# A change to a kernel

A Trainium2 kernel in raw Bass. Each change is traced through the code before it is run; then its result is given, and at the end why.

## The inputs

From the reference program:

~~~python
kernel_name = 'mk_vit_tower_d2_tok_img512_r4_e273f9'
~~~

The reference program's inputs, by name, type and shape:

~~~text
x: float32 [128, 2, 104, 104]
L0_tok_gamma: float32 [10, 104, 104]
L0_tok_beta: float32 [10, 104, 104]
L0_tok_W: float32 [128, 10, 8, 8]
L0_tok_b: float32 [128]
L0_attn_positions: float32 [256, 128]
L0_attn_scales: float32 [256]
L0_attn_values: float32 [256, 128]
L0_attn_W_out: float32 [128, 128]
L0_attn_b_out: float32 [128]
L0_ffn_weight: float32 [128, 128]
L1_ffn_router_w: float32 [64, 128]
L1_ffn_bias: float32 [64]
L1_ffn_shared_w_gate: float32 [2, 64, 128]
L1_ffn_shared_w_up: float32 [2, 64, 128]
L1_ffn_shared_w_down: float32 [2, 128, 64]
L1_ffn_w_gate: float32 [64, 64, 128]
L1_ffn_w_up: float32 [64, 64, 128]
L1_ffn_w_down: float32 [64, 128, 64]
~~~

## The kernel

This version passes the check below. Parts that the changes do not touch are left out, as marked.

~~~python
from contextlib import ExitStack
import concourse.bass as bass
from concourse import mybir
ALU = mybir.AluOpType
ACT = mybir.ActivationFunctionType
AX = mybir.AxisListType
F32 = mybir.dt.float32
BF16 = mybir.dt.bfloat16
I32 = mybir.dt.int32
U32 = mybir.dt.uint32
RMAX = bass.bass_isa.ReduceOp.max
B, CH, S, PATCH, HP = 128, 2, 104, 8, 4
NI = S // PATCH
T = NI * NI
D = 128
# ... lines 16 to 18 left out
TG = 4
# ... lines 20 to 51 left out
def after(eng, sem, value):
    if not isinstance(value, int) or value > 0:
        eng.wait_ge(sem, value)
# ... lines 55 to 96 left out
    def do(i, u):
        third, m = (u - late) % 3, (u - late) // 3
        c = 2 * m + (third == 2)
        for kind, lag, fn in parts:
            if kind == 'b':
                g = period * i + (u - lag)
                if not isinstance(g, int) or 0 <= g < nb:
                    fn(g, (u - lag) % 2, 3 * i + (u - lag) // 2)
            elif third != 1:
                g = 4 * i + (c - lag)
                if not isinstance(g, int) or r_first <= g < r_stop:
                    fn(g, (c - lag) % 4, i + (c - lag) // 4)
    longest = max([lag for kind, lag, fn in parts if kind == 'r'])
    stretch(eng, begin, end, place_of(max(r_first + longest, 4 + longest), late), min(nb, place_of(r_stop, late)),
            period, do)
def halves(fn):
    return lambda g, slot, rnd: fn(g, slot % 2, 2 * rnd + slot // 2)
def tiles_of(g, total=T):
    return min(TG, total - TG * g) if isinstance(g, int) else TG
def build(nc, io):
    def dram(name, shape):
        return nc.dram_tensor(name, shape, F32, kind="Internal").ap()
    h1d = dram("h1d", (B, T, D))
    h3d = dram("h3d", (N, D))
    h4d = dram("h4d", (N, D))
    ytk = dram("ytk", (128 * (NY + SPILL_Y), D))
    gbd = nc.dram_tensor("gbd", (18, T * D), BF16, kind="Internal").ap()
    xed = dram("xed", (ZR + 128 * (1 + SPILL_X), XW))
    out = io["out"].rearrange("b t d -> (b t) d")
    with ExitStack() as ctx:
        def sb(name, shape, dt=F32, c=ctx):
            return c.enter_context(nc.sbuf_tensor(name, shape, dt))
        def sem(name):
            return ctx.enter_context(nc.semaphore(name))
        bank = [ctx.enter_context(nc.psum_tensor(f"bank{i}", [128, 512], F32)) for i in range(4)]
        wide = [ctx.enter_context(nc.psum_tensor(f"wide{i}", [128, 1024], F32)) for i in range(2)]
        ident = sb("ident", [128, 128])
        identb = sb("identb", [128, 128], BF16)
        ones = sb("ones", [128, 128])
        onesb = sb("onesb", [128, 128], BF16)
        before = sb("before", [128, 128])
        beforeb = sb("beforeb", [128, 128], BF16)
        eps_ln = sb("eps_ln", [128, 1])
        tenth = sb("tenth", [128, 1])
        wq = sb("wq", [128, 128], BF16)
        fscale = sb("fscale", [128, 4])
        mur = sb("mur", [128, B, 2, 2])
        front(nc, io, sb, bank, wide, dict(
            ident=ident, identb=identb, ones=ones, onesb=onesb, before=before, beforeb=beforeb,
            eps_ln=eps_ln, tenth=tenth, wq=wq, fscale=fscale, mur=mur), h1d, gbd, ytk)
        back(nc, io, sb, sem, bank, wide, dict(
            ident=ident, identb=identb, ones=ones, onesb=onesb, before=before, beforeb=beforeb,
            wq=wq, fscale=fscale, mur=mur, eps_ln=eps_ln), h1d, h3d, h4d, xed, ytk, out)
def front(nc, io, sb0, bank, wide, c, h1d, gbd, ytk):
    used = []
    def sem(name):
        used.append(nc.alloc_semaphore(name=name))
        return used[-1]
    with ExitStack() as ctx:
        def sb(name, shape, dt=F32):
            return sb0(name, shape, dt, ctx)
        ident, ones, onesb = c["ident"], c["ones"], c["onesb"]
        H = sb("H", [128, T * D])
        img = H[:, 0:CH * S * S].rearrange("p (c r w) -> p c r w", c=CH, r=S)
        tok = H[:, :].rearrange("p (t d) -> p t d", d=D)
        w5 = sb("w5", [128, NCTX, D])
        gam = sb("gam", [128, T, NCTX])
        bet = sb("bet", [128, T, NCTX])
        tokb = sb("tokb", [1, D])
        post = sb("post", [128, NN])
        possq = sb("possq", [128, NN])
        psqr = sb("psqr", [1, NN])
        psq_parts = sb("psq_parts", [1, 3, NN], BF16)
        psq3 = sb("psq3", [3, NN], BF16)
        valt = sb("valt", [128, NN])
        wot = sb("wot", [128, D])
        bout = sb("bout", [1, D])
        v2 = sb("v2", [128, 2, D])
        scb = sb("scb", [128, NN])
        wffn = sb("wffn", [128, D])
# ... lines 177 to 182 stand in the diff
        mstdT = sb("mstdT", [18, 128], BF16)
        eps_tok = sb("eps_tok", [128, 1])
        tiny = sb("tiny", [128, 1])
        gbs = sb("gbs", [128, 2, 2, D])
        gparts = sb("gparts", [128, 2, 6, D], BF16)
        xs = sb("xs", [128, 2, TG, NCTX, 128])
        weff = sb("weff", [128, 2, TG, NCTX, 128])
        gbx = sb("gbx", [18, 2, TG * D], BF16)
        bst = sb("bst", [128, TG, 6])
        mv = sb("mv", [128, 2, TG, 2])
        std = sb("std", [128, 2, TG])
        rs0 = sb("rs0", [128, 2, TG])
        vr = sb("vr", [128, TG])
        xsq = sb("xsq", [128, 2, TG])
        xh = sb("xh", [128, 2, TG, D])
        xT = sb("xT", [128, TG, D])
        big = sb("big", [128, 6 * TG * NN])
        d2, lnr, rr = (big[:, i * TG * NN:(i + 1) * TG * NN].rearrange("p (j n) -> p j n", j=TG) for i in range(3))
        lg = big[:, 3 * TG * NN:5 * TG * NN].rearrange("p (s j n) -> p s j n", s=2, j=TG)
        mn = sb("mn", [128, 2, TG])
        zz = sb("zz", [128, 2, TG])
        rz = sb("rz", [128, TG])
        eT = big[:, 5 * TG * NN:6 * TG * NN].rearrange("p (j d) -> p j d", d=128)
        bst1 = sb("bst1", [128, TG, 6])
        mvs = sb("mvs", [128, TG, 2])
        mv1 = sb("mv1", [128, T, 2])
        hmax = sb("hmax", [128, T])
        hmin = sb("hmin", [128, T])
        hstd = sb("hstd", [128, T])
        am = sb("am", [128, 8])
        am2 = sb("am2", [128, 2])
        qtmp = sb("qtmp", [128, D])
        qm = sb("qm", [128, D])
        zeros = sb("zeros", [128, 384])
        ytz = ytk[0:128 * NY, :].rearrange("(p n) d -> p (n d)", p=128)
        s_img = [sem(f"s_img{i}") for i in range(4)]
        s_zero = sem("s_zero")
        yt_zero = sem("yt_zero")
        s_w = sem("s_w")
        s_first = sem("s_first")
        s_gpart = sem("s_gpart")
        s_pq = sem("s_pq")
        s_const = sem("s_const")
        s_fix = sem("s_fix")
        s_vc = sem("s_vc")
        s_sq = sem("s_sq")
        s_sh = sem("s_sh")
        s_var = sem("s_var")
        s_mstd = sem("s_mstd")
        s_mT = sem("s_mT")
        s_gb = sem("s_gb")
        s_gbs = sem("s_gbs")
        s_gbo = sem("s_gbo")
        s_psq = sem("s_psq")
# ... lines 237 to 242 stand in the diff
                sp.dma_start(H[:, i * w:(i + 1) * w], io["ximg"][:, i * w:(i + 1) * w]).then_inc(s_img[i], 16)
            image(0)
            for dst, src in ((w5, "w5"), (gam, "gam"), (bet, "bet")):
                sp.dma_start(dst[:, :, :], io[src]).then_inc(s_first, 16)
            sp.dma_start(tokb[:, :], io["tokb"]).then_inc(s_first, 16)
            for i in range(1, 4):
                image(i)
            for dst, src in ((post, "post"), (valt, "valt"), (wot, "wot"), (bout, "bout"), (wffn, "wffn")):
                sp.dma_start(dst[:, :], io[src]).then_inc(s_w, 16)
            sp.dma_start(scb[:, :], io["scales"].partition_broadcast(128)).then_inc(s_w, 16)
        def store_rows(sp):
            sp.wait_ge(s_gpart, 5)
            for i in range(3):
                rows = gbd[6 * i:6 * i + 6, :].rearrange("r (p d) -> p r d", d=D)
                for half, (p0, m) in enumerate(((0, 128), (128, T - 128))):
                    sp.dma_start(rows[p0:p0 + m], gparts[0:m, half, :, :]).then_inc(s_gbo, 16)
            sp.wait_ge(s_gbo, 96)
        def store_squares(sp):
            sp.wait_ge(s_psp, 5)
            for k in range(3):
                sp.dma_start(psq3[k:k + 1, :], psq_parts[:, k, :]).then_inc(s_ps3, 16)
        def constants(g):
            g.memset(c["ident"][:, :], 0.0).then_inc(s_const, 1)
            g.memset(c["before"][:, :], 0.0).then_inc(s_const, 1)
            g.memset(c["ones"][:, :], 1.0).then_inc(s_const, 1)
            g.memset(c["onesb"][:, :], 1.0).then_inc(s_const, 1)
            g.memset(c["eps_ln"][:, :], LN_EPS).then_inc(s_const, 1)
            g.memset(c["tenth"][:, :], 0.1).then_inc(s_const, 1)
            g.memset(eps_tok[:, :], TOK_EPS).then_inc(s_const, 1)
            g.memset(tiny[:, :], TINY).then_inc(s_const, 1)
            g.memset(gbs[:, :, :, :], 0.0).then_inc(s_const, 1)
            g.memset(zeros[:, :], 0.0).then_inc(s_zero, 1)
            g.memset(c["mur"][:, :, :, :], 0.0).then_inc(s_zero, 1)
            g.wait_ge(s_const, 9)
            g.affine_select(out=ident[:, :], in_=ident[:, :], compare_op=ALU.not_equal, fill=1.0, base=0,
                            pattern=[[-1, 128]], channel_multiplier=1).then_inc(s_fix, 1)
            g.affine_select(out=c["before"][:, :], in_=c["before"][:, :], compare_op=ALU.is_ge, fill=1.0,
                            base=0, pattern=[[-1, 128]], channel_multiplier=1).then_inc(s_fix, 1)
            g.wait_ge(s_fix, 2)
            g.tensor_copy(c["identb"][:, :], ident[:, :]).then_inc(s_fix, 1)
            g.tensor_copy(c["beforeb"][:, :], c["before"][:, :]).then_inc(s_fix, 1)
            g.wait_ge(s_fix, 4)
        def split_rows(g):
            g.wait_ge(s_gbs, 2)
            for k in range(3):
                part_k = gparts[:, :, 2 * k:2 * k + 2, :]
                g.tensor_copy(part_k, gbs[:, :, :, :]).then_inc(s_gpart, 1)
                if k < 2:
                    g.wait_ge(s_gpart, 2 * k + 1)
                    g.tensor_tensor(gbs[:, :, :, :], gbs[:, :, :, :], part_k, ALU.subtract).then_inc(s_gpart, 1)
                    g.wait_ge(s_gpart, 2 * k + 2)
        def split_squares(g):
            g.wait_ge(s_pq, 1)
            for k in range(3):
                g.tensor_copy(psq_parts[:, k, :], psqr[:, :]).then_inc(s_psp, 1)
                if k < 2:
                    g.wait_ge(s_psp, 2 * k + 1)
                    g.tensor_tensor(psqr[:, :], psqr[:, :], psq_parts[:, k, :], ALU.subtract).then_inc(s_psp, 1)
                    g.wait_ge(s_psp, 2 * k + 2)
        EDGES = [img[:, :, :, w0:w0 + HP] for w0 in (0, S - HP)] + [img[:, :, r0:r0 + HP, :] for r0 in (0, S - HP)]
        CORNERS = [img[:, :, r0:r0 + HP, w0:w0 + HP] for w0 in (0, S - HP) for r0 in (0, S - HP)]
        def weigh(v, link, base, dst):
            link(v.tensor_reduce(part[:, 30:31], part[:, base:base + 4], AX.X, ALU.add))
            link(v.tensor_reduce(part[:, 31:32], part[:, base + 4:base + 8], AX.X, ALU.add))
            link(v.tensor_reduce(part[:, 32:33], part[:, base + 8:base + 12], AX.X, ALU.add))
            link(v.scalar_tensor_tensor(part[:, 33:34], part[:, 30:31], 5.0, part[:, 32:33], ALU.mult, ALU.add))
            link(v.scalar_tensor_tensor(dst, part[:, 31:32], -2.0, part[:, 33:34], ALU.mult, ALU.add))
        def statistics(v):
            count = [0]
            def link(ins):
                count[0] += 1
                ins.then_inc(s_vc, 1)
                v.wait_ge(s_vc, count[0])
            w = CH * S * S // 4
            for i in range(4):
                v.wait_ge(s_img[i], 16)
                link(v.tensor_reduce(part[:, i:i + 1], H[:, i * w:(i + 1) * w], AX.X, ALU.add))
                if i == 0:
                    v.tensor_scalar(part[:, 60:61], part[:, 0:1], -1.0 / w, None, ALU.mult).then_inc(s_sh, 1)
                    v.wait_ge(s_sh, 1)
# ... lines 323 to 336 left out
            v.reciprocal(rstd[:, :], mstd[:, 1:2]).then_inc(s_mstd, 1)
# ... lines 338 to 346 left out
        def squares(a):
# ... lines 348 to 351 left out
            for i in range(4):
# ... lines 353 to 359 left out
                a.activation(big[:, 0:w], H[:, i * w:(i + 1) * w], ACT.Square, bias=part[:, 60:61],
                             accum_out=part[:, 16 + i:17 + i]).then_inc(s_sq, 1)
                a.wait_ge(s_sq, i + 1)
            for i, view in enumerate(EDGES + CORNERS):
                _, rows, cols = view.shape[1:]
                a.activation(big[:, 0:CH * rows * cols].rearrange("p (c r w) -> p c r w", c=CH, r=rows), view, ACT.Square,
                             bias=part[:, 60:61], accum_out=part[:, 20 + i:21 + i]).then_inc(s_sq, 1)
                a.wait_ge(s_sq, 5 + i)
            a.wait_ge(s_w, 96)
            a.activation(possq[:, :], post[:, :], ACT.Square).then_inc(s_psq, 1)
            a.wait_ge(s_psq, 1)
            a.activation(post[:, :], post[:, :], ACT.Copy, scale=-2.0).then_inc(s_psq, 1)
# ... lines 372 to 374 left out
            a.activation(mstd[:, 1:2], part[:, 44:45], ACT.Sqrt, bias=eps_tok[:, :]).then_inc(s_mstd, 1)
# ... lines 376 to 406 left out
        conv_done = sem("conv_done")
        h0_ready = sem("h0_ready")
        bn0 = sem("bn0")
        mv0 = sem("mv0")
        std0 = sem("std0")
        rs0_ready = sem("rs0_ready")
        vr_ready = sem("vr_ready")
        xsq_ready = sem("xsq_ready")
        xh_ready = sem("xh_ready")
# ... lines 416 to 430 left out
        out_done = sem("out_done")
        rz_ready = sem("rz_ready")
        h1_ready = sem("h1_ready")
        bn1 = sem("bn1")
        mvs_ready = sem("mvs_ready")
        mv1_ready = sem("mv1_ready")
        s_end = sem("s_end")
        s_std1 = sem("s_std1")
        s_am = sem("s_am")
        s_amall = sem("s_amall")
        s_rs1 = sem("s_rs1")
        s_mrT = sem("s_mrT")
        s_mur = sem("s_mur")
        psY = [bank[0], bank[1]]
        psT, psO = bank[2], bank[3]
        psD, psE = wide
        with nc.Block() as block:
            @block.sync
            def _(sp):
                begin_sp(sp)
                def load_x(g, slot, rnd):
                    nj = tiles_of(g)
                    after(sp, conv_done, g - 1)
                    sp.dma_start(xs[:, slot, 0:nj, :, :], io["xcol"][:, bass.ds(TG * g, nj), :, :])\
                        .then_inc(xs_in[slot], 16)
                def load_gb(g, slot, rnd):
                    nj = tiles_of(g)
                    sp.dma_start(gbx[:, slot, 0:nj * D], gbd[:, bass.ds(TG * D * g, nj * D)])\
                        .then_inc(gb_in[slot], 16)
                def clear(g, slot, rnd):
                    nj = tiles_of(g)
                    sp.dma_start(ytz[:, bass.ds(TG * TOPK * D * g, nj * TOPK * D)].rearrange("p (j n) -> p j n", n=384),
                                 zeros[:, :].unsqueeze(1).to_broadcast([128, 2 * nj, 384])).then_inc(yt_zero, 16)
                def store(g, slot, rnd):
                    nj = tiles_of(g)
                    sp.wait_ge(h1_ready, g + 1)
                    sp.dma_start(h1d[:, bass.ds(TG * g, nj), :], tok[:, bass.ds(TG * g, nj), :])\
                        .then_inc(h1_out[slot], 16)
                for g in range(2):
                    load_x(g, g, 0)
                store_rows(sp)
                for g in range(2):
                    load_gb(g, g, 0)
                store_squares(sp)
                sp.wait_ge(s_zero, 2)
                pipeline(sp, 0, GA, [(0, load_x), (0, load_gb), (2, clear), (7, store)], begin=2)
                sp.wait_ge(yt_zero, 16 * GA)
                sp.wait_ge(h1_out[0], 16 * (-(-GA // 2)))
                sp.wait_ge(h1_out[1], 16 * (GA // 2))
            @block.gpsimd
            def _(p):
                constants(p)
                p.wait_ge(s_first, 64)
                def fold(g, slot, rnd):
                    nj = tiles_of(g)
                    after(p, conv_done, g - 1)
                    for j in range(nj):
                        for k0, k1 in ((0, 3), (3, NCTX)):
                            ins = p.tensor_tensor(
                                weff[:, slot, j, k0:k1, :], w5[:, k0:k1, :],
                                gam[:, bass.ds(TG * g + j, 1), k0:k1].rearrange("p o c -> p (o c)").unsqueeze(2)
                                .to_broadcast([128, k1 - k0, 128]), ALU.mult)
                    ins.then_inc(weff_ready, 1)
                def scale(g, slot, rnd):
                    nj = tiles_of(g)
                    p.wait_ge(r_ready, g + 1)
                    after(p, lg_ready, g)
                    p.tensor_tensor(lnr[:, 0:nj, :], rr[:, 0:nj, :],
                                    scb[:, :].unsqueeze(1).to_broadcast([128, nj, NN]), ALU.mult).then_inc(rs_ready, 1)
                fold(0, 0, 0)
                split_rows(p)
                split_squares(p)
                fold(1, 1, 0)
                p.wait_ge(s_w, 96)
                pipeline(p, 0, GA, [(0, fold), (3, scale)], begin=2)
                p.wait_ge(s_am, 1)
                p.partition_all_reduce(am[:, 0:2], am2[:, :], 128, RMAX).then_inc(s_amall, 1)
            @block.tensor
            def _(pe):
                def conv_x(g, slot, rnd):
# ... lines 511 to 516 stand in the diff
                                      start=(j == 0 and k == 0), stop=False)
                def conv_gb(g, slot, rnd):
                    nj = tiles_of(g)
                    pe.wait_ge(gb_in[slot], 16 * (rnd + 1))
                    pe.matmul(psY[slot][:, 0:nj * D], mstdT[:, :], gbx[:, slot, 0:nj * D], start=False, stop=True)\
                        .then_inc(conv_done, 1)
                def turn(g, slot, rnd):
                    pe.wait_ge(xh_ready, g + 1)
                    after(pe, xT_ready, g)
                    for j in range(tiles_of(g)):
                        last = pe.transpose(psT[:, j * 128:(j + 1) * 128], xh[:, slot, j, :], ident[:, :])
                    last.then_inc(xt_done, 1)
                def cross(g, slot, rnd):
                    pe.wait_ge(xT_ready, g + 1)
                    after(pe, d2_ready, g)
                    pe.wait_ge(s_ps3, 48)
                    nj = tiles_of(g)
                    for j in range(0, nj, 2):
                        m = min(2, nj - j)
                        for i in range(j, j + m):
                            pe.matmul(psD[:, i * NN:(i + 1) * NN], xT[:, i, :], post[:, :], start=(i == j), stop=False)
                        last = pe.matmul(psD[:, j * NN:(j + m) * NN], onesb[0:3, :],
                                         psq3[:, :].unsqueeze(1).to_broadcast([3, m, NN]), start=False, stop=True)
                    last.then_inc(cross_done, 1)
                def turn_probs(g, slot, rnd):
                    pe.wait_ge(ex_ready, g + 1)
                    after(pe, eT_ready, g)
                    for j in range(tiles_of(g)):
                        for a in range(2):
                            last = pe.transpose(psE[:, (2 * j + a) * 128:(2 * j + a + 1) * 128],
                                                lg[:, slot, j, a * 128:(a + 1) * 128], ident[:, :])
                    last.then_inc(et_done, 1)
                def mix(g, slot, rnd):
                    pe.wait_ge(eT_ready, g + 1)
                    after(pe, h1_ready, g)
                    for j in range(tiles_of(g)):
                        for a in range(2):
                            last = pe.matmul(psO[:, j * D:(j + 1) * D], eT[:, 2 * j + a, :], v2[:, a, :],
                                             start=(a == 0), stop=(a == 1))
                    last.then_inc(out_done, 1)
                row_terms(pe)
                mixed_values(pe)
                position_squares(pe)
                conv_x(0, 0, 0)
                turn_moments(pe)
                pe.wait_ge(s_mT, 2)
                conv_gb(0, 0, 0)
                conv_x(1, 1, 0)
                conv_gb(1, 1, 0)
                turn(0, 0, 0)
                pipeline(pe, 0, GA, [(2, cross), (4, turn_probs), (0, conv_x), (0, conv_gb), (1, turn), (4, mix)], begin=2)
                pe.wait_ge(xT_ready, GA)
                pe.wait_ge(s_rs1, 1)
                for half, (t0, m) in enumerate(zip((0, HALF[0]), HALF)):
                    pe.transpose(psT[0:m, half * 128:(half + 1) * 128], hmin[:, t0:t0 + m], ident[:, :])
                    last = pe.transpose(psT[0:m, (2 + half) * 128:(3 + half) * 128], mv1[:, t0:t0 + m, 0], ident[:, :])
                last.then_inc(s_mrT, 1)
            @block.scalar
            def _(a):
                def copy_h0(g, slot, rnd):
                    a.wait_ge(conv_done, g + 1)
                    nj = tiles_of(g)
                    a.activation(tok[:, bass.ds(TG * g, nj), :], psY[slot][:, 0:nj * D].rearrange("p (j d) -> p j d", d=D),
                                 ACT.Copy, scale=rstd[:, 0:1]).then_inc(h0_ready, 1)
# ... lines 581 to 591 stand in the diff
                    nj = tiles_of(g)
                    a.activation(xT[:, 0:nj, :].rearrange("p j d -> p (j d)"), psT[:, 0:nj * D], ACT.Copy).then_inc(xT_ready, 1)
                def distance(g, slot, rnd):
                    nj = tiles_of(g)
                    a.wait_ge(xsq_ready, g + 1)
                    a.wait_ge(cross_done, g + 1)
                    after(a, lg_ready, g)
                    for j in range(nj):
                        last = a.activation(d2[:, j, :], psD[:, j * NN:(j + 1) * NN], ACT.Relu, bias=xsq[:, slot, j:j + 1])
                    last.then_inc(d2_ready, 1)
                    a.wait_ge(d2_ready, g + 1)
                    a.activation(lnr[:, 0:nj, :], d2[:, 0:nj, :], ACT.Ln, bias=tiny[:, :]).then_inc(lnd_ready, 1)
                    a.wait_ge(lnd_ready, g + 1)
                    a.activation(d2[:, 0:nj, :], lnr[:, 0:nj, :], ACT.Exp, scale=0.5).then_inc(dist_ready, 1)
                def inverse(g, slot, rnd):
                    nj = tiles_of(g)
                    a.wait_ge(dist_ready, g + 1)
                    after(a, lg_ready, g)
                    a.activation(lnr[:, 0:nj, :], d2[:, 0:nj, :], ACT.Ln, bias=c["tenth"][:, :]).then_inc(ln_ready, 1)
                    a.wait_ge(ln_ready, g + 1)
                    a.activation(rr[:, 0:nj, :], lnr[:, 0:nj, :], ACT.Exp, scale=-1.0).then_inc(r_ready, 1)
                def probs(g, slot, rnd):
                    a.wait_ge(mn_ready, g + 1)
                    after(a, rz_ready, g - 1)
                    for j in range(tiles_of(g)):
                        last = a.activation(lg[:, slot, j, :], lg[:, slot, j, :], ACT.Exp, scale=-1.0,
                                            bias=mn[:, slot, j:j + 1], accum_out=zz[:, slot, j:j + 1])
                    last.then_inc(ex_ready, 1)
                def copy_eT(g, slot, rnd):
                    nj = tiles_of(g)
                    a.wait_ge(et_done, g + 1)
                    after(a, out_done, g)
                    a.activation(eT[:, 0:2 * nj, :].rearrange("p j d -> p (j d)"), psE[:, 0:nj * 256], ACT.Copy)\
                        .then_inc(eT_ready, 1)
                squares(a)
                a.wait_ge(s_psq, 3)
                a.activation(psqr[:, :], wide[1][0:1, 0:NN], ACT.Copy).then_inc(s_pq, 1)
# ... lines 629 to 634 stand in the diff
                a.activation(hstd[:, :], mv1[:, :, 1], ACT.Sqrt, bias=c["eps_ln"][:, :]).then_inc(s_std1, 1)
            @block.vector
            def _(v):
                def stats(src, dst6, dst2, nj, done6, done2, g):
                    for j in range(nj):
                        last = v.bn_stats(dst6[:, j, :], src(j))
                    last.then_inc(done6, 1)
                    v.wait_ge(done6, g + 1)
                    v.nop(nofuse=True)
                    for j in range(nj):
                        last = v.bn_aggr(dst2(j), dst6[:, j, :])
# ... lines 646 to 659 stand in the diff
                                           ALU.mult, ALU.mult).then_inc(vr_ready, 1)
                    v.wait_ge(vr_ready, g + 1)
                    v.tensor_tensor(xsq[:, slot, 0:nj], vr[:, 0:nj], rs0[:, slot, 0:nj], ALU.mult).then_inc(xsq_ready, 1)
                def correct(g, slot, rnd):
                    nj = tiles_of(g)
                    v.wait_ge(r_ready, g + 1)
                    v.scalar_tensor_tensor(d2[:, 0:nj, :], d2[:, 0:nj, :], 0.1, rr[:, 0:nj, :], ALU.add, ALU.mult)\
                        .then_inc(t_ready, 1)
                def logits(g, slot, rnd):
                    nj = tiles_of(g)
                    v.wait_ge(t_ready, g + 1)
                    v.wait_ge(rs_ready, g + 1)
                    after(v, et_done, g - 1)
                    v.scalar_tensor_tensor(lg[:, slot, 0:nj, :], d2[:, 0:nj, :], 2.0, lnr[:, 0:nj, :],
                                           ALU.subtract, ALU.mult).then_inc(lg_ready, 1)
                    v.wait_ge(lg_ready, g + 1)
                    v.tensor_reduce(mn[:, slot, 0:nj], lg[:, slot, 0:nj, :], AX.X, ALU.min).then_inc(mn_ready, 1)
                def residual(g, slot, rnd):
                    nj = tiles_of(g)
                    v.wait_ge(ex_ready, g + 1)
                    v.reciprocal(rz[:, 0:nj], zz[:, slot, 0:nj]).then_inc(rz_ready, 1)
                    v.wait_ge(rz_ready, g + 1)
                    v.wait_ge(out_done, g + 1)
                    for j in range(nj):
                        t = tok[:, bass.ds(TG * g + j, 1), :].rearrange("p o d -> p (o d)")
                        last = v.scalar_tensor_tensor(t, psO[:, j * D:(j + 1) * D], rz[:, j:j + 1], t, ALU.mult, ALU.add)
                    last.then_inc(h1_ready, 1)
                def stats1(g, slot, rnd):
                    nj = tiles_of(g)
                    v.wait_ge(h1_ready, g + 1)
                    here = tok[:, bass.ds(TG * g, nj), :]
                    v.tensor_reduce(hmax[:, bass.ds(TG * g, nj)], here, AX.X, ALU.max)
                    v.tensor_reduce(hmin[:, bass.ds(TG * g, nj)], here, AX.X, ALU.min)
                    stats(lambda j: tok[:, bass.ds(TG * g + j, 1), :].rearrange("p o d -> p (o d)"), bst1,
                          lambda j: mvs[:, j, :], nj, bn1, mvs_ready, g)
                    v.wait_ge(mvs_ready, g + 1)
                    v.tensor_reduce(mv1[:, bass.ds(TG * g, nj), :], mvs[:, 0:nj, :].unsqueeze(3), AX.X, ALU.max)\
                        .then_inc(mv1_ready, 1)
                statistics(v)
                pipeline(v, 0, GA, [(3, correct), (1, stats0), (3, logits), (1, normalise0), (5, residual),
                                    (5, stats1)])
                count = [0]
                s_vf = s_end
                def link(ins):
                    count[0] += 1
                    ins.then_inc(s_vf, 1)
                    v.wait_ge(s_vf, count[0])
                v.wait_ge(mv1_ready, GA)
                link(v.tensor_tensor(hmax[:, :], hmax[:, :], mv1[:, :, 0], ALU.subtract))
                link(v.tensor_tensor(hmin[:, :], mv1[:, :, 0], hmin[:, :], ALU.subtract))
                link(v.tensor_tensor(hmax[:, :], hmax[:, :], hmin[:, :], ALU.max))
                v.wait_ge(s_std1, 1)
                link(v.reciprocal(hmin[:, :], hstd[:, :]))
                v.nop(nofuse=True).then_inc(s_rs1, 1)
                link(v.tensor_tensor(hmax[:, :], hmax[:, :], hmin[:, :], ALU.mult))
                link(v.tensor_reduce(am2[:, 0:1], hmax[:, :], AX.X, ALU.max))
                link(v.tensor_reduce(am[:, 2:3], wffn[:, :], AX.X, ALU.max))
                link(v.tensor_reduce(am[:, 3:4], wffn[:, :], AX.X, ALU.min))
                link(v.tensor_scalar(am[:, 3:4], am[:, 3:4], -1.0, None, ALU.mult))
                v.tensor_tensor(am2[:, 1:2], am[:, 2:3], am[:, 3:4], ALU.max).then_inc(s_am, 1)
                v.wait_ge(s_amall, 1)
                link(v.tensor_scalar(am[:, 0:2], am[:, 0:2], 1e-12, None, ALU.max))
                link(v.reciprocal(am[:, 4:6], am[:, 0:2]))
                link(v.tensor_scalar(am[:, 6:8], am[:, 4:6], FP8_MAX, None, ALU.mult))
                link(v.tensor_copy(c["fscale"][:, 0:1], am[:, 6:7]))
                link(v.tensor_tensor(am[:, 2:3], am[:, 0:1], am[:, 1:2], ALU.mult))
                link(v.tensor_scalar(c["fscale"][:, 1:2], am[:, 2:3], 1.0 / FP8_MAX / FP8_MAX, None, ALU.mult))
                quantise(v, link, wffn[:, :], am[:, 7:8], qtmp[:, :], qm[:, :], c["wq"][:, :])
                v.wait_ge(s_mrT, 1)
                v.wait_ge(s_zero, 2)
                mur = c["mur"]
                for half, m in enumerate(HALF):
                    link(v.tensor_scalar(mur[0:m, :, half, 0], psT[0:m, half * 128:(half + 1) * 128],
                                         c["fscale"][0:m, 0:1], None, ALU.mult))
                for half, m in enumerate(HALF):
                    v.scalar_tensor_tensor(mur[0:m, :, half, 1], psT[0:m, (2 + half) * 128:(3 + half) * 128], -1.0,
                                           mur[0:m, :, half, 0], ALU.mult, ALU.mult).then_inc(s_mur, 1)
                v.wait_ge(s_mur, 2)
    nc.clear_and_free_semaphores(used)
    nc.all_engine_barrier()
def quantise(v, link, src, scale, tmp, mag, dst):
    link(v.tensor_scalar(tmp, src, scale, FP8_MAX, ALU.mult, ALU.min))
    link(v.tensor_scalar(mag.bitcast(I32), tmp.bitcast(I32), 0x7F800000, None, ALU.bitwise_and))
    link(v.tensor_scalar(mag, mag, MINEXP, ROUND, ALU.max, ALU.mult))
    link(v.scalar_tensor_tensor(tmp, tmp, -FP8_MAX, mag, ALU.max, ALU.add))
    link(v.tensor_tensor(dst, tmp, mag, ALU.subtract))
def back(nc, io, sb0, sem, bank, wide, c, h1d, h3d, h4d, xed, ytk, out):
    ident, identb, ones, onesb = c["ident"], c["identb"], c["ones"], c["onesb"]
    before, beforeb, wq, fscale, mur = c["before"], c["beforeb"], c["wq"], c["fscale"], c["mur"]
    NB = B // 2
    GR = GA
    ES = 4
    EI = 8
    C1 = GSTEPS[0][1]
    early = ExitStack()
    def sb(name, shape, dt=F32):
        return sb0(name, shape, dt)
    def sb_early(name, shape, dt=F32):
        return sb0(name, shape, dt, early)
    def entries(engine, table, first, count, top):
        return nc.values_load_multi_w_load_instructions(
            table[0:1, bass.ds(first, count)], engines=[engine], min_val=0, max_val=top,
            skip_runtime_bounds_check_because="the chip computes the table and keeps it within the bounds")[1]
    wgu = sb("wgu", [128, NE, 2 * F])
    wdt = sb("wdt", [F, NE, D])
    rwt = sb("rwt", [128, NE])
# ... lines 766 to 845 left out
    the = sb("the", [128, 2, TG, F])
# ... lines 847 to 894 left out
    with nc.Block() as block:
        @block.gpsimd
        def _(p):
# ... lines 898 to 910 left out
            def scatter(g, slot, rnd):
# ... lines 912 to 916 left out
                for j in range(nj):
                    for k in range(TOPK):
                        p.indirect_dma_start(
                            xed[:, :], bass.IndirectOffsetOnAxis(ap=idxs[:, slot, j, k:k + 1], axis=0),
                            xr[:, slot, j, :], None).then_inc(scat[slot], 16)
            def spread(q, slot, rnd):
# ... lines 923 to 925 left out
                for j in range(TG):
                    p.indirect_dma_start(
                        ytk[:, :], bass.IndirectOffsetOnAxis(ap=idxy[:, slot, j:j + 1], axis=0),
# ... lines 929 to 933 left out
        def _(sp):
            def load_h1(g, slot, rnd):
                after(sp, n["h2_r"], g - 1)
                src = h1d[bass.ds(2 * g, 2), :, :].rearrange("b t d -> t b d")
                sp.dma_start(h1s[:, slot, 0:4:2, :], src[0:HALF[0]]).then_inc(h1_in[slot], 16)
                sp.dma_start(h1s[0:HALF[1], slot, 1:4:2, :], src[HALF[0]:T]).then_inc(h1_in[slot], 16)
            def store_h3(g, slot, rnd):
                sp.wait_ge(n["h3_r"], g + 1)
                dst = h3d[bass.ds(2 * T * g, 2 * T), :].rearrange("(b t) d -> t b d", t=T)
# ... lines 943 to 945 left out
            def load_h3(g, slot, rnd):
# ... lines 947 to 952 left out
                sp.dma_start(h3s[:, slot, 0:nj, :],
                             h3d[bass.ds(TG * 128 * g, nj * 128), :].rearrange("(p j) d -> p j d", p=128))\
                    .then_inc(h3_in[slot], 16)
            def store_h4(g, slot, rnd):
                nj = tiles_of(g)
                sp.wait_ge(n["h4_r"], g + 1)
                sp.dma_start(h4d[bass.ds(TG * 128 * g, nj * 128), :].rearrange("(p j) d -> p j d", p=128),
                             h4[:, slot, 0:nj, :]).then_inc(h4_out[slot], 16)
            def load_weights(g, slot, rnd):
                sp.dma_start(wgu[:, bass.ds(g, 1), :], io["wgu"][:, bass.ds(g, 1), :]).then_inc(n["s_wt"], 16)
                sp.dma_start(wdt[:, bass.ds(g, 1), :], io["wdt"][:, bass.ds(g, 1), :]).then_inc(n["s_wt"], 16)
# ... lines 964 to 972 left out
            def load_rows(q, slot, rnd):
# ... lines 974 to 976 left out
                for j, row in enumerate(rows):
                    sp.dma_start(xin[:, slot, j, :], xed[bass.ds(row, 128), :]).then_inc(xin_in[slot], 16)
            def load_y(g, slot, rnd, kept=False):
                nj = tiles_of(g)
                after(sp, n["ot_r"], g - 1)
                sp.dma_start(yg[:, slot, 0:nj, :, :],
                             ytk[0:128 * NY, :].rearrange("(p t k) d -> p t k d", p=128, k=TOPK)[:, bass.ds(TG * g, nj), :, :])\
# ... lines 984 to 986 left out
                sp.dma_start(h4s[:, slot, 0:nj, :],
                             h4d[bass.ds(TG * 128 * g, nj * 128), :].rearrange("(p j) d -> p j d", p=128))\
                    .then_inc(h4_in[slot], 16)
            def store_out(g, slot, rnd):
                nj = tiles_of(g)
                sp.wait_ge(n["ot_r"], g + 1)
                sp.dma_start(out[bass.ds(TG * 128 * g, nj * 128), :].rearrange("(p j) d -> p j d", p=128),
# ... lines 994 to 1005 left out
            def zero_tail(q, slot, rnd):
                row, = entries(SP, ttail, q - 2 * ES, 1, ZR - 128)
                sp.dma_start(xed[bass.ds(row, 128), :], zrow[:, :]).then_inc(n["tail_z"], 16)
# ... lines 1009 to 1030 left out
        def _(pe):
# ... lines 1032 to 1117 left out
            def up(q, slot, rnd):
# ... lines 1119 to 1122 left out
                for j, e in enumerate(experts):
                    last = pe.matmul(eG[slot % 2][:, j * 128:(j + 1) * 128], xeT[:, slot % 2, j, :],
                                     wgu[:, bass.ds(e, 1), :].rearrange("p o f -> p (o f)"), start=True, stop=True)
# ... lines 1126 to 1133 left out
            def down(q, slot, rnd):
# ... lines 1135 to 1138 left out
                for j, e in enumerate(experts):
                    last = pe.matmul(eO[slot % 2][:, j * D:(j + 1) * D], hT[:, slot % 2, j, :],
                                     wdt[:, bass.ds(e, 1), :].rearrange("p o f -> p (o f)"), start=True, stop=True)
# ... lines 1142 to 1179 left out
        def _(a):
# ... lines 1181 to 1191 left out
            def expo(g, slot, rnd):
# ... lines 1193 to 1195 left out
                for h, (e, ps, m) in enumerate(((e0, pS0, HALF[0]), (e1, pS1, HALF[1]))):
                    for i in range(2):
                        last = a.activation(e[0:m, i, 0:T], ps[0:m, T * i:T * i + T], ACT.Exp, scale=SCALE,
                                            accum_out=zsum[0:m, slot, 2 * i + h:2 * i + h + 1])
                    last.then_inc(n["e_r"], 1)
            def norm_q(g, slot, rnd):
                a.wait_ge(h1_in[slot], 32 * (rnd + 1))
                a.activation(mrs[:, slot, :], mur[:, bass.ds(2 * g, 2), :, :].rearrange("p i h m -> p (i h m)"), ACT.Copy)\
# ... lines 1204 to 1206 left out
                for j in range(4):
                    last = a.activation(xq[:, j, :], h1s[:, slot, j, :], ACT.Identity, scale=mrs[:, slot, 2 * j:2 * j + 1],
                                        bias=mrs[:, slot, 2 * j + 1:2 * j + 2])
                last.then_inc(n["xq_r"], 1)
            def root_x(g, slot, rnd):
                a.wait_ge(n["mvc_r"], g + 1)
                after(a, n["rb_r"], g)
                a.activation(sdb[:, :], mvc[:, :, 1], ACT.Sqrt, bias=c["eps_ln"][:, :]).then_inc(n["sdb_r"], 1)
            def root_r(g, slot, rnd):
# ... lines 1216 to 1218 left out
                a.activation(sdc[:, 0:nj], mvd[:, 0:nj, 1], ACT.Sqrt, bias=c["eps_ln"][:, :]).then_inc(n["sdc_r"], 1)
# ... lines 1220 to 1225 left out
            def tanh(g, slot, rnd):
# ... lines 1227 to 1229 left out
                a.activation(th[:, 0:nj, :], rC[:, 0:nj * 128].rearrange("p (j f) -> p j f", j=nj),
                             ACT.Tanh, scale=0.5).then_inc(n["th_r"], 1)
            def probs(g, slot, rnd):
                a.wait_ge(n["nl_r"], g + 1)
                after(a, n["den_r"], g)
                for j in range(tiles_of(g)):
                    last = a.activation(ex[:, j, :], lo[:, j, 0:NE], ACT.Exp, bias=top1[:, slot % 2, j:j + 1],
# ... lines 1237 to 1240 left out
                a.activation(e6[:, 0:tiles_of(g), :], d6[:, 0:tiles_of(g), :], ACT.Exp).then_inc(n["e6_r"], 1)
# ... lines 1242 to 1246 left out
            def tanh_e(q, slot, rnd):
                a.wait_ge(n["geu_done"], q + 1)
                after(a, n["ae_r"], q - 1)
                a.activation(the[:, slot % 2, :, :], eG[slot % 2][:, :].rearrange("p (j f) -> p j f", j=TG)[:, :, 0:F],
                             ACT.Tanh, scale=0.5).then_inc(n["the_r"], 1)
            def copy_y(q, slot, rnd):
# ... lines 1253 to 1256 left out
                for j in range(TG):
                    last = a.activation(yo[:, slot % ES, j, :], eO[slot % 2][:, j * D:(j + 1) * D], ACT.Copy,
                                        scale=gi[:, slot, j, 0:1])
# ... lines 1260 to 1264 left out
        def _(v):
            def stats(src, dst6, dst2, nj, done6, done2, g):
                for j in range(nj):
                    last = v.bn_stats(dst6[:, j, :], src[:, j, :])
                last.then_inc(n[done6], 1)
                v.wait_ge(n[done6], g + 1)
                v.nop(nofuse=True)
                for j in range(nj):
                    last = v.bn_aggr(dst2[:, j, :], dst6[:, j, :])
                last.then_inc(n[done2], 1)
                v.wait_ge(n[done2], g + 1)
# ... lines 1276 to 1292 left out
            def ffn_out(g, slot, rnd):
# ... lines 1294 to 1299 left out
                stats(h2[:, slot, :, :], bstc, mvc, 4, "bnc", "mvc_r", g)
# ... lines 1301 to 1320 left out
            def stats_r(g, slot, rnd):
                v.wait_ge(h3_in[slot], 16 * (rnd + 1))
                after(v, n["x4_r"], g)
                stats(h3s[:, slot, :, :], bstd, mvd, tiles_of(g), "bnd", "mvd_r", g)
# ... lines 1325 to 1526 left out
            def pick(q, slot, rnd):
                v.wait_ge(xin_in[slot % ES], 64 * (2 * rnd + slot // ES + 1))
                after(v, n["found_r"], q)
                v.tensor_tensor(match[:, :, :], xini[:, slot % ES, :, XI + 2:XG],
                                texpb[:, bass.ds(TG * q, TG)].unsqueeze(2).to_broadcast([128, TG, TOPK]), ALU.is_equal)\
# ... lines 1532 to 1647 left out
~~~

## The check

Each version is built for the chip and then run in the instruction-level simulator with its race detector on. The run must end, and the outputs must be finite and agree with the reference within bounds. A version can fail by a data race, a semaphore race, a deadlock, NaN or inf, wrong values, a read of memory that it has not written, or a refusal by the build. The simulator fills memory that was never written with NaN and refuses most reads of bytes that still belong to an earlier tile. The race detector takes semaphore waits and drains, with what follows from them, as order. Queue order serves between TensorE's matmuls and transposes, except in the row-tile case below; on another engine it does not order a compute instruction's write after an earlier compute instruction's read, whatever the distance. It also counts as data races, when nothing orders them, two engines on one PSUM bank and 32-partition quadrant, reads included; two matmuls from different row tiles of one tiling mode into one bank and quadrant; and two Pool instructions in which different Q7 cores both read or both write the same 16 partitions, the cores being counted from each operand's start partition. A wait on an engine's compute instruction covers its earlier compute instructions. Most reads of SBUF or PSUM bytes last written under another tensor's name are refused, padding included.

## Change 1, to the kernel above

~~~diff
--- before.py
+++ after.py
@@ -177,6 +177,7 @@
         part = sb("part", [128, 64])
         mstd = sb("mstd", [128, 2])
         rstd = sb("rstd", [128, 1])
+        rstdf = sb("rstdf", [128, 2])
         mparts = sb("mparts", [128, 3, 2], BF16)
         mrest = sb("mrest", [128, 2])
         mpairs = sb("mpairs", [128, 3, 3, 2])
@@ -237,6 +238,7 @@
         s_psp = sem("s_psp")
         s_ps3 = sem("s_ps3")
         s_v2 = sem("s_v2")
+        s_rstdf = sem("s_rstdf")
         def begin_sp(sp):
             w = CH * S * S // 4
             def image(i):
@@ -511,6 +513,7 @@
                     pe.wait_ge(xs_in[slot], 16 * (rnd + 1))
                     pe.wait_ge(weff_ready, g + 1)
                     after(pe, h0_ready, g - 1)
+                    after(pe, xh_ready, g - 1)
                     for j in range(tiles_of(g)):
                         for k in range(NCTX):
                             pe.matmul(psY[slot][:, j * D:(j + 1) * D], xs[:, slot, j, k, :], weff[:, slot, j, k, :],
@@ -581,11 +584,12 @@
                 def inverse_std(g, slot, rnd):
                     a.wait_ge(mv0, g + 1)
                     nj = tiles_of(g)
-                    a.activation(std[:, slot, 0:nj], mv[:, slot, 0:nj, 1], ACT.Ln, bias=c["eps_ln"][:, :])\
-                        .then_inc(std0, 1)
+                    a.activation(std[:, slot, 0:nj], mv[:, slot, 0:nj, 1], ACT.Ln, scale=rstdf[:, 0:1],
+                                 bias=c["eps_ln"][:, :]).then_inc(std0, 1)
                     a.wait_ge(std0, g + 1)
                     after(a, xsq_ready, g - 1)
-                    a.activation(rs0[:, slot, 0:nj], std[:, slot, 0:nj], ACT.Exp, scale=-0.5).then_inc(rs0_ready, 1)
+                    a.activation(rs0[:, slot, 0:nj], std[:, slot, 0:nj], ACT.Exp, scale=-0.5, bias=rstdf[:, 1:2])\
+                        .then_inc(rs0_ready, 1)
                 def copy_xT(g, slot, rnd):
                     a.wait_ge(xt_done, g + 1)
                     after(a, cross_done, g)
@@ -629,6 +633,9 @@
                 a.wait_ge(s_mstd, 3)
                 a.nop(nofuse=True)
                 a.preload_act_table_set("natural_log_exp_and_others")
+                a.activation(rstdf[:, 0:1], rstd[:, :], ACT.Square).then_inc(s_rstdf, 1)
+                a.activation(rstdf[:, 1:2], rstd[:, :], ACT.Ln).then_inc(s_rstdf, 1)
+                a.wait_ge(s_rstdf, 2)
                 pipeline(a, 0, GA, [(2, distance), (4, copy_eT), (2, inverse), (0, copy_h0), (1, copy_xT), (3, probs),
                                     (0, inverse_std)])
                 a.wait_ge(mv1_ready, GA)
@@ -646,14 +653,14 @@
                     last.then_inc(done2, 1)
                 def stats0(g, slot, rnd):
                     v.wait_ge(h0_ready, g + 1)
-                    stats(lambda j: tok[:, bass.ds(TG * g + j, 1), :].rearrange("p o d -> p (o d)"), bst,
+                    stats(lambda j: psY[slot][:, j * D:(j + 1) * D], bst,
                           lambda j: mv[:, slot, j, :], tiles_of(g), bn0, mv0, g)
                 def normalise0(g, slot, rnd):
                     nj = tiles_of(g)
                     after(v, xt_done, g - 1)
                     v.wait_ge(rs0_ready, g + 1)
                     for j in range(nj):
-                        last = v.tensor_scalar(xh[:, slot, j, :], tok[:, bass.ds(TG * g + j, 1), :].rearrange("p o d -> p (o d)"),
+                        last = v.tensor_scalar(xh[:, slot, j, :], psY[slot][:, j * D:(j + 1) * D],
                                                mv[:, slot, j, 0:1], rs0[:, slot, j:j + 1], ALU.subtract, ALU.mult)
                     last.then_inc(xh_ready, 1)
                     v.scalar_tensor_tensor(vr[:, 0:nj], mv[:, slot, 0:nj, 1], float(D), rs0[:, slot, 0:nj],
~~~

### Trace

1. The hunks in order.
 - 177: new SBUF tensor `rstdf` [128, 2] F32, 8 bytes per partition.
 - 237: new semaphore `s_rstdf`, registered in `used`.
 - 511: `conv_x` gains `after(pe, xh_ready, g - 1)` before its writes to `psY[slot]` (`bank[0]`, `bank[1]`).
 - 581: `inverse_std` takes `scale=rstdf[:, 0:1]` on Ln and `bias=rstdf[:, 1:2]` on Exp.
 - 629: ScalarE fills both `rstdf` columns before its pipeline and waits for `s_rstdf` 2.
 - 646: `stats0` and `normalise0` read `psY[slot]` instead of `tok`.

2. Who writes `rstdf`, and is its source ready? `rstd` is written by `v.reciprocal(rstd[:, :], mstd[:, 1:2]).then_inc(s_mstd, 1)`. ScalarE passes `a.wait_ge(s_mstd, 3)` before the Square and the second Ln. The left-out lines hide at least one increment of `s_mstd`, but the old `copy_h0` reads `rstd[:, 0:1]` behind this same wait, and the printed increments show the Sqrt into `mstd` feeding the reciprocal. The Square writes column 0 and the Ln column 1, each adding 1; `a.wait_ge(s_rstdf, 2)` needs both. Every later reader of `rstdf` is on ScalarE behind that wait, and nothing writes it again. No byte is read unwritten.

3. Is `s_rstdf` safe as a semaphore? It has two increments, one wait at the full count, and joins `used`, which is cleared after the Block. No intermediate value is waited on.

4. Operands. `scale=` as a [128, 1] pointer is legal on ScalarE by the Trainium skill's page on activation LUTs, which allows scale and bias as immediates or per-partition pointers; `norm_q` also uses this form. The Ln input `mv[:, slot, 0:nj, 1]` is as before. VectorE `bn_stats` and `tensor_scalar` now each have one PSUM tensor input; pointer scalars `mv`, `rs0` stay in SBUF. The PSUM page allows VectorE one tensor input from PSUM, and fp32 reads are aligned: column j*128 starts at byte 512*j inside a 2 KiB bank. The output `xh` is SBUF. All start at partition 0.

5. Activation set. Does the Square after `preload_act_table_set("natural_log_exp_and_others")` hit a missing table? The Trainium skill says cheap functions appear in every set as filler and lists square with the 1-ULP functions, and that a back-end pass loads whatever set an activation needs. At worst one extra load follows, before the pipeline. No wrong result comes from it on the printed lines.

6. Arithmetic. Let y be `psY` and r be `rstd`; `tok` receives h = r*y per partition. Mean and variance of y are now m and s. Ln gives ln(r²s + eps); Exp gives exp(-0.5*ln(r²s + eps) + ln r) = r/sqrt(r²s + eps). Then (y - m) times that equals (h - rm)/sqrt(var h + eps), the old value. Does `xsq` still hold? `vr` = s * D * rs0, then times `rs0` gives D*s*r²/(r²s + eps), again the old value. `rstd` is the reciprocal of a Sqrt with a positive bias, so Ln of it is finite. `tok` still receives the scaled h for `residual` and `stats1`.

7. PSUM sharing, group 0 (slot 0, `bank[0]`). `conv_x(0)` and `conv_gb(0)` write; `conv_done` becomes 1. `copy_h0(0)` waits for 1, reads the bank, and raises `h0_ready` to 1. `stats0(0)` opens with `v.wait_ge(h0_ready, g + 1)` = 1, so the two readers are not on the bank together. `normalise0(0)` waits for `rs0_ready` 1, later on the same engine. Its last `tensor_scalar` raises `xh_ready` to 1, covering the earlier VectorE reads, `bn_stats` included.

8. Reuse of the bank. `conv_x(2)` waits for `h0_ready` 1 and, by the new line, `xh_ready` 1, so all reads of group 0 precede the `start=True` matmul. Group 3 waits for `xh_ready` 2, covering `bank[1]`. A middle trip, g = 20: `xh_ready` 19 covers `normalise0(18)`, same slot 0. The last, with T = 169 and TG = 4 giving 43 groups: g = 42 waits for 41, covering `normalise0(40)`; one tile is used. `copy_h0(42)` follows `conv_done` 43, which follows that matmul, so ScalarE cannot meet VectorE's old reads either. The unconditional form of `after` for a loop expression behaves alike.

9. Other users of banks 0 and 1. `row_terms`, `mixed_values`, `position_squares` and `turn_moments` are left out; the first three precede `conv_x(0)`, and VectorE's new reads come only behind `h0_ready`. Where `turn_moments` writes is not printed. It is issued before `conv_gb(0)`, and `stats0(0)` is behind `conv_done` 1, so TensorE is past it. After the last group the final transposes use `psT`, `bank[2]`.

10. Deadlock? In TensorE's order at trip u, `conv_x(u)` wants `xh_ready` u - 1. At trip u - 1 `turn(u - 2)` already waited for `xh_ready` u - 1; at u = 2 the prologue's `turn(0, 0, 0)` waited for 1. The new wait is always met before it is reached, so it adds no cycle. It does add a wait that orders the bank explicitly. `conv_x(0)` and `conv_x(1)` get -1 and 0, which `after` skips.

11. `tok` without its former VectorE readers. `residual(g)` rewrites `tok` in place; VectorE has itself passed `h0_ready` g + 1 in `stats0(g)`, so ScalarE's write is ordered. The waits of `stats0` and `normalise0` stay. `mv`, `std`, `rs0` slots keep their waits, `after(a, xsq_ready, g - 1)` among them.

12. Space: 8 bytes, padding aside, is small growth.

13. Weighing: the riskiest new access is VectorE's late read of `psY[slot]` in `normalise0`, against TensorE's restart and ScalarE's read of that bank. `after(pe, xh_ready, g - 1)` closes the first, and `h0_ready` in `stats0` the second. The algebra keeps the values. The forecast is a pass, the residue of doubt lying in the left-out lines and the builder's view of the new activations.

Verdict before the run: it passes the check (chance of passing: 90 in 100).

### Result

The version passed the check. It also gave the right result on a Trainium2 chip.

## Why change 1 passed

A near version failed with a data race:

~~~text
PsumBankConflict: PSUM bank conflict (core 0): Activation READ(bank0) and the earlier DVE READ(bank0) both use PSUM bank 0, partitions 0-31, and nothing orders them: the earlier instruction is DVE instruction #41 and engine Activation is only synchronized with DVE instructions through #37.
Prior Instruction I-1551 : DVE BNStats out=[dt.float32@bst_set+18:[[24, 128], [1, 6]]] in=[dt.float32@bank0_set+384:[[512, 128], [1, 128]]]  update:S[bn0]++1
[cut]
~~~

From that version to this one:

~~~diff
--- before.py
+++ after.py
@@ -653,5 +653,5 @@
                     last.then_inc(done2, 1)
                 def stats0(g, slot, rnd):
-                    v.wait_ge(conv_done, g + 1)
+                    v.wait_ge(h0_ready, g + 1)
                     stats(lambda j: psY[slot][:, j * D:(j + 1) * D], bst,
                           lambda j: mv[:, slot, j, :], tiles_of(g), bn0, mv0, g)
@@ -688,5 +688,4 @@
                     v.wait_ge(rz_ready, g + 1)
                     v.wait_ge(out_done, g + 1)
-                    v.wait_ge(h0_ready, g + 1)
                     for j in range(nj):
                         t = tok[:, bass.ds(TG * g + j, 1), :].rearrange("p o d -> p (o d)")
~~~

The most fragile place is the move of VectorE's reads from `tok` in SBUF to `psY[slot]`. `copy_h0` already reads that bank on ScalarE, so two engines now read one PSUM bank after the same matmuls.

The line that keeps it right is `v.wait_ge(h0_ready, g + 1)` in `stats0`. `h0_ready` rises only when `copy_h0(g)` completes, so `bn_stats` starts after ScalarE has left the bank. In the other direction, `after(pe, xh_ready, g - 1)` states that `conv_x(g)` comes after `normalise0(g - 2)` has finished with that slot; as step 10 found, TensorE's earlier `turn(g - 2)` already waits for the same count. `copy_h0(g)` in turn waits for `conv_done`.

The near version waited there for `conv_done`, the event `copy_h0` itself waits for, so both reads started unordered. Its message names `I-1551`, a DVE `BNStats` of `bank0_set+384` updating `bn0`: tile j = 3 of a slot-0 group, DVE instruction #41, with ScalarE synchronised only through #37. The Activation read's instruction is not in the part of the message shown; in the printed code the only ScalarE read of `psY` is `copy_h0`.

The rule comes from the check and the message: two engines on one PSUM bank and quadrant conflict, reads included. The Trainium skill's PSUM page agrees, measuring `PSUM_COLLISION` for a ScalarE read against a VectorE read. The chip run of this version also gave the right result.

The trace in hindsight. Step 7 decided it: `stats0` waits for `h0_ready`, so the two readers of the bank are separated. Step 8 closed the restart of the bank by TensorE; its numbers recount: 43 groups from T = 169, `xh_ready` 19 at g = 20, and 41 at g = 42.

No step that bears on the result is false. Step 5's "At worst one extra load" is too low: if Square lay outside the preloaded set, its set would be loaded and the Ln and Exp would then need at least one more load.

Step 2 rested on a left-out increment of `s_mstd`, of which two are printed against a wait for 3. Step 9 rested on the unprinted `turn_moments`. Step 5 left the activation set to the builder. The pass and the chip result settle that none of these breaks this version's result; whether an extra table load occurs stays open.

To carry over. When a change makes a second engine read a PSUM bank that another engine already reads, in the same 32-partition quadrant, check that one of the two readers waits for the other's completion, directly or through other waits, and not merely for the matmul that feeds both, and that the next matmul into the bank waits for the last reader.
